# A change to a kernel

A Trainium2 kernel in raw Bass. Each change is traced through the code before it is run; then its result is given, and at the end why.

## The inputs

From the reference program:

~~~python
kernel_name = 'mk_prb_d1_jaxref_r8_dfd5ea'
_drawn_inputs = setup_inputs
def setup_inputs(seed: int=0):
    np.random.seed(seed)
    _w = jnp.asarray
    def _L0_attn_setup():
        import jax, jax.numpy as jnp
        import numpy as np
        NUM_HEADS = 16
        D_KV = 64
        NUM_BUCKETS = 32
        MAX_DISTANCE = 128
        def _relative_position_bucket(rel_pos, num_buckets=NUM_BUCKETS, max_distance=MAX_DISTANCE):
            nb = num_buckets // 2
            buckets = (rel_pos > 0).astype(jnp.int32) * nb
            rel = jnp.abs(rel_pos)
            max_exact = nb // 2
            is_small = rel < max_exact
            rel_if_large = max_exact + (jnp.log(jnp.maximum(rel, 1).astype(jnp.float32) / max_exact) / np.log(max_distance / max_exact) * (nb - max_exact)).astype(jnp.int32)
            rel_if_large = jnp.minimum(rel_if_large, nb - 1)
            return buckets + jnp.where(is_small, rel, rel_if_large)
        key = jax.random.key(seed)
        ks = jax.random.split(key, 6)
        B, S, D = (2, 256, 128)
        s = 1.0 / np.sqrt(D)
        return {'hidden_states': jax.random.normal(ks[0], (B, S, D), jnp.float32), 'Wq': jax.random.normal(ks[1], (D, NUM_HEADS * D_KV), jnp.float32) * s, 'Wk': jax.random.normal(ks[2], (D, NUM_HEADS * D_KV), jnp.float32) * s, 'Wv': jax.random.normal(ks[3], (D, NUM_HEADS * D_KV), jnp.float32) * s, 'Wo': jax.random.normal(ks[4], (NUM_HEADS * D_KV, D), jnp.float32) * s, 'rel_emb': jax.random.normal(ks[5], (NUM_BUCKETS, NUM_HEADS), jnp.float32)}
    _L0_attn_in = _L0_attn_setup()
    def _L0_ffn_setup():
        import jax, jax.numpy as jnp
        import numpy as np
        B, S, D, E, F = (2, 256, 128, 14, 256)
        key = jax.random.key(seed)
        k = jax.random.split(key, 4)
        h = jax.random.normal(k[0], (B, S, D), dtype=jnp.float32)
        router_w = jax.random.normal(k[1], (D, E), dtype=jnp.float32) * 0.02
        w1 = jax.random.uniform(k[2], (E, D, F), dtype=jnp.float32, minval=-1.0, maxval=1.0) * float(np.sqrt(6.0 / D))
        w2 = jax.random.uniform(k[3], (E, F, D), dtype=jnp.float32, minval=-1.0, maxval=1.0) * float(np.sqrt(6.0 / F))
        b1 = jnp.zeros((E, F), dtype=jnp.float32)
        b2 = jnp.zeros((E, D), dtype=jnp.float32)
        return {'h': h, 'router_w': router_w, 'w1': w1, 'b1': b1, 'w2': w2, 'b2': b2}
    _L0_ffn_in = _L0_ffn_setup()
    _d = {'L0_attn_hidden_states': _L0_attn_in['hidden_states'], 'L0_attn_Wq': _L0_attn_in['Wq'], 'L0_attn_Wk': _L0_attn_in['Wk'], 'L0_attn_Wv': _L0_attn_in['Wv'], 'L0_attn_Wo': _L0_attn_in['Wo'], 'L0_attn_rel_emb': _L0_attn_in['rel_emb'], 'L0_ffn_router_w': _L0_ffn_in['router_w'], 'L0_ffn_w1': _L0_ffn_in['w1'], 'L0_ffn_b1': _L0_ffn_in['b1'], 'L0_ffn_w2': _L0_ffn_in['w2'], 'L0_ffn_b2': _L0_ffn_in['b2']}
    _x0 = _d['L0_attn_hidden_states']
    _d['L0_attn_hidden_states'] = jax.random.normal(jax.random.fold_in(jax.random.key(seed), 1), (1, 2048, 128), dtype=_x0.dtype)
    del _x0
    return _d
def setup_inputs(seed=0):
    import zlib
    import numpy as np
    out = dict(_drawn_inputs(seed))
    spreads = {'L0_ffn_b1': (0.0, 0.8), 'L0_ffn_b2': (0.0, 0.8)}
    factors = {}
    for name, (base, spread) in spreads.items():
        noise = np.random.default_rng([zlib.crc32(name.encode()), seed]).standard_normal(out[name].shape)
        drawn = base * np.exp(spread * noise) if base else spread * noise
        out[name] = jnp.asarray(drawn.astype(out[name].dtype))
    for name, factor in factors.items():
        out[name] = (out[name] * factor).astype(out[name].dtype)
    return out
~~~

## The kernel

This version passes the check below. Parts that the changes do not touch are left out, as marked.

~~~python
from contextlib import ExitStack
import concourse.bass as bass
from concourse import mybir
F32 = mybir.dt.float32
F32R = mybir.dt.float32r
ALU = mybir.AluOpType
ACT = mybir.ActivationFunctionType
AX = mybir.AxisListType
P = 128
S = 2048
D = 128
H = 16
DH = 64
NB = 32
E = 14
F = 256
FH = F // P
T = S // P
QB = 512
CH = S // QB
TC = QB // P
PAIRS = H // 2
STEPS = T // 2
SLOT = CH * STEPS
RING = 2
FAR = 91
EPS = 1e-5
CREDIT = 2
LOW = -3.0e38
WE = 1280
WN = 512
TE = 1152
TN = 384
GW = WE + 2 * WN
PADS = 8
MT = (S + E * (P - 1)) // P
XG = -(-MT // TC)
IDENT, TRI, RANK, THR, TILES = GW, GW + P, GW + 2 * P, GW + 2 * P + E, GW + 2 * P + E + T
CW = TILES + MT
QK, VAL, MAX, MROW, OUT, SORTED = range(6)
DA = DH + 1
DO = D + 1
QK_STEPS = (0,3,6,9)
LOW_PLACE = 2
MROW_STEP = 29
SPLIT_BELOW = 100
OVER = 64
BUDGET = 3450
def near_windows(c, j):
    found = []
    for z in range(2):
        kt = 2 * j + z
        if -1 <= kt - TC * c <= TC:
            right = kt - TC * c >= 2
            lo, hi = (-FAR + 1, 2 * P) if right else (-P, P + FAR - 1)
            off = P * kt - QB * c
            a, b = max(0, lo + off), min(QB, hi + off)
            found.append((z, a, b, int(right), a - off + P))
    return found
def near_columns(c, j):
    return sum(b - a for _, a, b, _, _ in near_windows(c, j))
SPLIT = [(c, j) for c in range(CH) for j in range(STEPS)
         if near_columns(c, j) <= SPLIT_BELOW and (c, j) != (CH - 1, STEPS - 1)]
SPLITS = len(SPLIT)
def splits_to(c, j):
    return sum(1 for q in SPLIT if q <= (c, j))
MAX_ORDER = sorted(((t, b) for t in range(T) for b in range(CH)), key=lambda q: max(q[0] // TC, q[1]))
def slot_tasks(first):
    steps = [[[], [], [], []] for _ in range(SLOT)]
    load = [sum(b - a + OVER for _, a, b, _, _ in near_windows(*divmod((s + 1) % SLOT, STEPS))) +
            (2 * QB + OVER) * (divmod(s, STEPS) in SPLIT) for s in range(SLOT)]
    reserved = set()
    for c, s in enumerate(QK_STEPS):
        steps[s][0].append((QK, c))
        steps[s + 1][1].append((VAL, c))
        reserved |= {(s, 1), (s, 2), (s, 3), (s + 1, 0)}
        load[s + 1] += 2 * (QB + OVER) + QB // 2
        for half in range(2):
            s = (STEPS * (c + 1) + 2) % SLOT
            load[s] += 2 * (D + OVER) + 2 * OVER
            if not first:
                steps[s][2 + half].append((OUT, 2 * c + half))
    n = 0
    for s in range(MROW_STEP - 1):
        cap = 4 - (divmod(s - 1, STEPS) in SPLIT)
        for place in range(4):
            if sum(t[0] == MAX for q in steps[s] for t in q) < cap and n < CH * T and not steps[s][place] and (s, place) not in reserved and load[s] + QB + OVER <= BUDGET:
                t, b = MAX_ORDER[n]
                if s > QK_STEPS[max(t // TC, b)]:
                    steps[s][place].append((MAX, n))
                    load[s] += QB + OVER
                    n += 1
    assert n == CH * T
    steps[MROW_STEP][1].append((MROW, 0))
    return steps
FIRST_TASKS = slot_tasks(True)
TURN_TASKS = slot_tasks(False)
def final_tasks():
    steps = [[[t for t in place if t[0] == OUT] for place in step] for step in slot_tasks(False)]
    for m in range(XG):
        steps[10 + 2 * m][1].append((SORTED, m))
    return steps
def flat(steps):
    return [task for step in steps for place in step for task in place]
FINAL_TASKS = final_tasks()
PREP = len(flat(FIRST_TASKS))
TASKS = len(flat(TURN_TASKS))
OUTS = 2 * CH
def qk_done(tasks, m):
    return flat(tasks).index((QK, m)) + 1
NEAR_STEPS = [(c, j) for c in range(CH) for j in range(STEPS) if near_windows(c, j)]
NEARS = len(NEAR_STEPS)
def far_right(t, b):
    return QB * b - P * t >= 2 * P
def right_based(c, j):
    return 2 * j - TC * c >= 2
def build(nc, x, wq, wk, wv, wo, rel_emb, router_w, w1, b1, w2, b2, consts, out):
    ctx = ExitStack()
    with ctx:
        def sb(name, shape, dt=F32):
            return ctx.enter_context(nc.sbuf_tensor(name, shape, dt))
        def sem(name):
            return ctx.enter_context(nc.semaphore(name))
        g_dram = nc.dram_tensor("bias_by_distance", (H, GW), F32, kind="Internal").ap()
        emax_dram = nc.dram_tensor("max_tables", (H, P, TE), F32, kind="Internal").ap()
        enear_dram = nc.dram_tensor("near_tables", (2, H, P, TN), F32, kind="Internal").ap()
        xs_dram = nc.dram_tensor("sorted_tokens", (MT * P, D), F32, kind="Internal").ap()
        ys_dram = nc.dram_tensor("sorted_outputs", (MT * P, D), F32, kind="Internal").ap()
        ident = sb("ident", [P, P])
        relb = sb("relb", [NB, H])
        wv_sb = sb("wv_sb", [P, H * DH])
        wide = sb("wide", [P, max(S + GW, MT * P)])
        g_sb = wide[0:H, S:S + GW]
# ... lines 134 to 140 left out
        epst = sb("epst", [P, 1])
# ... lines 142 to 146 left out
        k_l1 = [sb(f"k_l1{p}", [P, S], F32R) for p in range(2)]
        v_sb = [sb(f"v_sb{p}", [P, T, DA]) for p in range(2)]
        v_h1 = [sb(f"v_h1{p}", [P, T, DA], F32R) for p in range(2)]
# ... lines 150 to 156 left out
        right_side = sb("right_side", [P, T, CH])
        mcol = sb("mcol", [P, T])
        wait_carrier = sb("wait_carrier", [P, T * CH])
        mrow = sb("mrow", [T, P], F32R)
        probs = [sb(f"probs{r}", [P, 2, QB]) for r in range(RING)]
# ... lines 162 to 165 left out
        wo_sb = sb("wo_sb", [DA, H + 1, DO])
        rw = sb("rw", [P, E])
        ones = sb("ones", [P, P])
# ... lines 169 to 173 left out
        less, expd, top, ranked, place, place2, over = (
            xs[:, :, :].rearrange("p j d -> p (j d)")[:, T * D + n * T * E:T * D + (n + 1) * T * E].rearrange(
                "p (a b) -> p a b", b=T if n == 6 else E) for n in range(7))
# ... lines 177 to 180 left out
        seen = [sb(f"seen{p}", [P, PADS + T, E]) for p in range(2)]
        ntiles = [sb(f"ntiles{p}", [P, PADS + E]) for p in range(2)]
# ... lines 183 to 189 left out
        zeros = sb("zeros", [P, D])
# ... lines 191 to 196 left out
        sc = [ctx.enter_context(nc.psum_tensor(f"sc{p}", [P, 2, QB], F32)) for p in range(2)]
        ob = [ctx.enter_context(nc.psum_tensor(f"ob{p}", [P, QB], F32)) for p in range(2)]
        mb = [ctx.enter_context(nc.psum_tensor(f"mb{p}", [P, QB], F32)) for p in range(2)]
# ... lines 200 to 204 left out
        fixed_set = sem("fixed_set")
# ... lines 206 to 211 left out
        g_ready = sem("g_ready")
        g_copied = sem("g_copied")
# ... lines 214 to 226 left out
        task_ready = sem("task_ready")
        task_done = sem("task_done")
# ... lines 229 to 244 left out
        h_done = sem("h_done")
        e_ready = sem("e_ready")
        e_copied = sem("e_copied")
        ys_out = sem("ys_out")
        gathered = [sem(f"gathered{c}") for c in range(CH)]
        y_done = sem("y_done")
        y_out = sem("y_out")
        def task_bank(hh, k):
            return mb[(PREP + TASKS * hh + k) % 2]
        def tasks_before(g):
            return PREP + TASKS * g
        block = ctx.enter_context(nc.Block())
        @block.sync
        def _(sp):
            def load_w(par, h):
                sp.dma_start(wqk[:, par, 0:DH], wq[:, bass.ds(h * DH, DH)]).then_inc(w_in[par], 16)
                sp.dma_start(wqk[:, par, DH:2 * DH], wk[:, bass.ds(h * DH, DH)]).then_inc(w_in[par], 16)
            def skewed(first, n, base, width):
                return bass.AP(tensor=g_dram.tensor, offset=first * GW + base + P, ap=[[GW, n], [-1, P], [1, width]])
            def load_emax(par, h):
                sp.dma_start(e_max[par][:, :], emax_dram[bass.ds(h, 1)].rearrange("a p c -> (a p) c")).then_inc(emax_in[par], 16)
            def load_enear(par, h):
                for v in range(2):
                    sp.dma_start(e_near[par][:, v, :],
                                 enear_dram[v, bass.ds(h, 1)].rearrange("a p c -> (a p) c")).then_inc(enear_in[par], 16)
            sp.dma_start(y[:, :, :], x[0].rearrange("(t p) d -> p t d", p=P)).then_inc(x_in, 16)
            sp.dma_start(ident[:, :], consts[:, IDENT:IDENT + P]).then_inc(consts_in, 16)
            sp.dma_start(masks[:, :], consts[0:NB, 0:GW]).then_inc(consts_in, 16)
            sp.dma_start(relb[:, :], rel_emb).then_inc(consts_in, 16)
            sp.dma_start(wv_sb[:, :], wv).then_inc(consts_in, 16)
            load_w(0, 0)
            load_w(1, 1)
# ... lines 277 to 281 left out
            sp.dma_start(b1_sb[:, :, :], b1.rearrange("e (f p) -> p e f", p=P),
                         allow_slow_non_contiguous=True).then_inc(biases_in, 16)
            sp.wait_ge(fixed_set, FIXED)
            sp.dma_start(wo_sb[0:DH, 1:H + 1, 0:D], wo.rearrange("(h k) d -> k h d", k=DH)).then_inc(wo_in, 16)
            sp.dma_start(xs_dram.rearrange("(j p) d -> p j d", p=P),
                         zeros[:, :].unsqueeze(1).to_broadcast([P, MT, D])).then_inc(zeros_out, 16)
            sp.wait_ge(g_copied, 5)
            sp.dma_start(g_dram, g_sb[:, :]).then_inc(g_out, 16)
            sp.wait_ge(g_out, 16)
            for lo, n in ((0, 2), (2, H - 2)):
# ... lines 292 to 300 left out
            def row_of_maxima(par, n):
                sp.wait_ge(task_done, n)
                sp.dma_start(q_m[par][DH:DH + 1, :].bitcast(F32), mrow[:, :].bitcast(F32)).then_inc(mrow_in, 16)
            row_of_maxima(0, PREP)
            def pair(i, last):
                for hh in range(2):
                    g = 2 * i + hh
                    sp.wait_ge(task_done, tasks_before(g))
                    if not last:
                        load_w(hh, g + 2)
# ... lines 311 to 313 left out
                    if not (last and hh):
                        sp.wait_ge(probs_used, RING + SLOT * g)
                        load_enear(1 - hh, g + 1)
                        if last:
# ... lines 318 to 324 left out
            def load_tile(u, n):
                e = sp.value_load(owner_i[0:1, bass.ds(n, 1)], min_val=0, max_val=E - 1)
                sp.dma_start(w1_sb[u][:, :], w1[bass.ds(e, 1)].rearrange("a d f -> (a d) f")).then_inc(tile_in[u], 16)
                sp.dma_start(w2_sb[u][:, :, :],
                             w2[bass.ds(e, 1)].rearrange("a (f p) d -> p (a f) d", p=P)).then_inc(tile_in[u], 16)
            def store_tiles(n, count):
                sp.wait_ge(e_copied, CREDIT + n + count)
                sp.dma_start(ys_dram[bass.ds(n * P, count * P), :].rearrange("(j p) d -> p j d", p=P),
                             xs[:, bass.ds(n, count), :]).then_inc(ys_out, 16)
# ... lines 334 to 343 left out
                load_tile(n % 4, n)
            n = 4 * (MT // 4 - 1)
            store_tiles(n, 4)
            store_tiles(n + 4, MT - n - 4)
            sp.wait_ge(y_done, T)
            sp.dma_start(out[0].rearrange("(t p) d -> p t d", p=P), y[:, :, :]).then_inc(y_out, 16)
            sp.wait_ge(y_out, 16)
        @block.gpsimd
        def _(pool):
            pool.wait_ge(zeros_out, 16)
            pool.wait_ge(slots_done, 1)
            for t in range(T):
                pool.indirect_dma_start(xs_dram, bass.IndirectOffsetOnAxis(ap=slot_u[:, t:t + 1], axis=0),
                                        xn[:, t, :], None).then_inc(scattered, 16)
            pool.wait_ge(ys_out, 16 * (MT // 4 + 1))
            for t in range(T):
                pool.indirect_dma_start(xn[:, t, :], None, ys_dram,
                                        bass.IndirectOffsetOnAxis(ap=slot_u[:, t:t + 1], axis=0)).then_inc(gathered[t // TC], 16)
        @block.tensor
        def _(pe):
            pe.wait_ge(consts_in, 64)
            for n in range(5):
                a, b = n * QB, min(GW, (n + 1) * QB)
                if n >= 2:
                    pe.wait_ge(g_copied, n - 1)
                pe.matmul(mb[n % 2][0:H, 0:b - a], relb[:, :], masks[:, a:b], start=True, stop=True).then_inc(g_ready, 1)
            for c in range(CH):
                pe.wait_ge(xn_done, TC * (c + 1))
                for t in range(TC):
                    mm = pe.transpose(sc[c // 2][:, c % 2, t * P:(t + 1) * P], xn[:, TC * c + t, :], ident[:, :])
                mm.then_inc(xt_ready, 1)
            pe.wait_ge(late_in, 80)
            pe.wait_ge(xt_copied, CH)
            for t in range(T):
                mm = pe.matmul(ob[0][:, t * E:(t + 1) * E], xnT[:, t * P:(t + 1) * P], rw[:, :], start=True, stop=True)
            mm.then_inc(logits_ready, 1)
            def prepare(par, kind, n, bank, wv_of_head, w_count, tasks_of, qk_before, m_count):
                if kind == QK:
                    if n == 0:
                        pe.wait_ge(w_in[par], w_count)
                    return pe.matmul(bank[:, :], wqk[:, par, :], xnT[:, n * QB:(n + 1) * QB], start=True, stop=True)
                if kind == VAL:
                    for t in range(TC):
                        tok = (TC * n + t) * P
                        mm = pe.matmul(bank[:, t * DH:(t + 1) * DH], xnT[:, tok:tok + P], wv_of_head,
                                       start=True, stop=True)
                    return mm
                if kind == MAX:
                    t, b = MAX_ORDER[n]
                    chunk = max(t // TC, b)
                    if n == 0 or chunk > max(MAX_ORDER[n - 1][0] // TC, MAX_ORDER[n - 1][1]):
                        pe.wait_ge(task_done, qk_before + qk_done(tasks_of, chunk))
                    return pe.matmul(bank[:, :], q_hl[par][:, t * P:(t + 1) * P],
                                     k_hh[par][:, b * QB:(b + 1) * QB], start=True, stop=True)
                pe.wait_ge(mcol_done, m_count)
                return pe.transpose(bank[0:T, 0:P], mcol[:, :], ident[:, :])
            def scores(par, c, j, z, step):
                kt = 2 * j + z
                pe.matmul(sc[step % 2][:, z, :], k_hh[par][:, kt * P:(kt + 1) * P],
                          q_hl[par][:, c * QB:(c + 1) * QB], start=True, stop=False)
                mm = pe.matmul(sc[step % 2][:, z, :], k_l1[par][0:DA, kt * P:(kt + 1) * P],
                               q_m[par][0:DA, c * QB:(c + 1) * QB], start=False, stop=True)
                if z:
                    mm.then_inc(scores_ready, 1)
            pe.wait_ge(hot_done, 1)
            pe.wait_ge(fixed_set, FIXED)
            hotv = hot[:, :, :].rearrange("p t e -> p (t e)")
            pe.matmul(ob[1][:, 0:T * E], tri[:, :], hotv, start=True, stop=True)
            pe.matmul(ob[1][:, T * E:2 * T * E], ones[:, :], hotv, start=True, stop=True).then_inc(prefix_ready, 1)
            pe.transpose(ob[0][:, 0:P], ident[:, :], ident[:, :]).then_inc(probs_used, RING - 1)
            pe.wait_ge(g_copied, 5)
            for k, (kind, n) in enumerate(flat(FIRST_TASKS)):
                if k >= 2:
                    pe.wait_ge(task_done, k - 1)
                prepare(0, kind, n, mb[k % 2], wv_sb[:, 0:DH], 32, FIRST_TASKS, 0, 1).then_inc(task_ready, 1)
            pe.wait_ge(mrow_in, 16)
            for z in range(2):
                scores(0, 0, 0, z, 0)
            pe.wait_ge(wo_in, 16)
            pe.wait_ge(slots_done, 1)
            pe.matmul(ob[1][0:DA, :], ones[:, 0:DA], ident[:, :].unsqueeze(1).to_broadcast([P, TC, P]),
                      start=True, stop=False)
            def values(par, c, j, n, g):
                r = (STEPS * c + j) % RING
                if j == 0:
                    pe.wait_ge(o_stored, CREDIT - 1 + CH * g + c)
                if (c, j) in SPLIT:
                    pe.wait_ge(p_lo_done, SPLITS * g + splits_to(c, j))
# ... lines 432 to 444 left out
            def project(m, w, bank):
                for t in range(2):
                    q = (2 * m + t) * P
                    mm = pe.matmul(bank[:, t * DO:(t + 1) * DO], o_sb[:, q:q + P], w, start=True, stop=True)
                return mm
            def pair(i, last):
                for hh in range(2):
# ... lines 452 to 454 left out
                    done = [0]
                    def tasks(s, place):
                        for kind, m in turn[s][place]:
                            k = done[0]
                            bank = task_bank(hh, k)
                            pe.wait_ge(task_done, tasks_before(g) + k - 1)
                            if kind == OUT:
                                pe.wait_ge(o_stored, CREDIT + CH * g + (m // 2 + 1) % CH)
                                head = g if m // 2 == CH - 1 else g + 1
                                w = wo_sb[:, bass.ds(head, 1), :].rearrange("p a d -> p (a d)")
# ... lines 465 to 470 left out
                            else:
                                wv_of_head = wv_sb[:, bass.ds((g + 1) * DH, DH)]
                                mm = prepare(1 - hh, kind, m, bank, wv_of_head, 32 * (i + 1 + hh),
                                             TURN_TASKS, tasks_before(g), g + 2)
                            mm.then_inc(task_ready, 1)
                            done[0] += 1
                    for s in range(SLOT):
# ... lines 478 to 498 left out
            values(1, CH - 1, STEPS - 1, SLOT * H - 1, H - 1)
            pe.wait_ge(o_stored, CREDIT + CH * H)
            for half in range(2):
                pe.wait_ge(task_done, LAST_TASK + half - 1)
                project(2 * (CH - 1) + half, wo_sb[:, H, :], mb[(LAST_TASK + half) % 2]).then_inc(task_ready, 1)
            pe.wait_ge(task_done, LAST_TASK + 2)
            def hidden(u, n, count):
                pe.wait_ge(tile_in[u], count)
                for f in range(FH):
                    mm = pe.matmul(sc[u % 2][:, 0, f * P:(f + 1) * P], w1_sb[u][:, f * P:(f + 1) * P],
                                   xsT[:, bass.ds(n * P, P)], start=True, stop=True)
                mm.then_inc(h_ready, 1)
            def outputs(u, n):
                e = pe.value_load(owner_i[0:1, bass.ds(n, 1)], min_val=0, max_val=E - 1)
                pe.wait_ge(h_done, n + 1)
                pe.wait_ge(e_copied, CREDIT - 1 + n)
                o = ob[u % 2][:, 0:D]
                pe.matmul(o, ones[0:1, :], b2_sb[:, bass.ds(e, 1), :].rearrange("p a d -> p (a d)"),
                          start=True, stop=False)
                for f in range(FH):
                    mm = pe.matmul(o, hid[u % 2][:, f, :], w2_sb[u][:, f, :], start=False, stop=(f == FH - 1))
                mm.then_inc(e_ready, 1)
# ... lines 521 to 524 left out
                for u in range(4):
                    hidden((u + 1) % 4, 4 * i + u + 1, 32 * (i + 1 + (u + 1) // 4))
                    outputs(u, 4 * i + u)
            outputs(0, MT - 1)
        @block.scalar
        def _(act):
            act.wait_ge(stat_done, T + 1)
            act.wait_ge(fixed_set, FIXED)
            act.activation(rstd[:, :], mv[:, :, 1], ACT.Sqrt, bias=epst[:, 0:1]).then_inc(std_done, 1)
            for c in range(CH):
                act.wait_ge(xt_ready, c + 1)
                act.activation(xnT[:, c * QB:(c + 1) * QB], sc[c // 2][:, c % 2, :], ACT.Copy).then_inc(xt_copied, 1)
            act.wait_ge(route, 2)
            act.activation(expd[:, :, :], less[:, :, :], ACT.Exp).then_inc(route_exp, 1)
            def parts(par, n, bank):
                cols = slice(n * QB, (n + 1) * QB)
                act.activation(q_m[par][0:DH, cols], bank[0:DH, :], ACT.Copy)
                act.activation(q_hl[par][0:DH, cols], bank[0:DH, :], ACT.Copy)
                act.activation(k_hh[par][DH:P, cols], bank[DH:P, :], ACT.Copy)
                act.activation(k_hh[par][0:DH, cols], bank[DH:P, :], ACT.Copy).then_inc(hi_done, 1)
            def high_values(par, n, bank):
                v = bank[:, 0:TC * DH].rearrange("p (t d) -> p t d", d=DH)
                act.activation(v_sb[par][:, TC * n:TC * (n + 1), 0:DH], v, ACT.Copy)
                act.activation(v_h1[par][:, TC * n:TC * (n + 1), 0:DH], v, ACT.Copy).then_inc(hi_done, 1)
            def high_probs(c, j, n):
                if (c, j) in SPLIT:
                    act.wait_ge(probs_used, n + RING - 1)
                    act.wait_ge(exp_done, CREDIT + n + 1)
                    r = (STEPS * c + j) % RING
                    act.activation(p_hi[r][:, :, :], probs[r][:, :, :], ACT.Copy).then_inc(p_hi_done, 1)
            def store(c, used):
                act.wait_ge(probs_used, used)
                act.activation(o_sb[:, c * QB:(c + 1) * QB], ob[c % 2][0:DA, :], ACT.Copy).then_inc(o_stored, 1)
            def exponentials(par, g, c, j, n, s):
                if near_windows(c, j):
                    act.wait_ge(near_added, NEARS * g + sum(1 for q in NEAR_STEPS if q <= (c, j)))
                else:
                    act.wait_ge(scores_ready, n + 1)
                before = STEPS * c + j - RING
                if before >= 0 and (before // STEPS, before % STEPS) in SPLIT:
                    act.wait_ge(p_lo_done, SPLITS * g + splits_to(before // STEPS, before % STEPS))
                else:
                    act.wait_ge(probs_used, n + RING - 1)
                bias = e_near[par][:, 0, 0:1] if right_based(c, j) else 0.0
                act.activation(probs[s % RING][:, :, :], sc[s % 2][:, :, :], ACT.Exp, bias=bias).then_inc(exp_done, 1)
            for k, (kind, m) in enumerate(flat(FIRST_TASKS)):
                if kind == QK:
                    act.wait_ge(task_ready, k + 1)
                    parts(0, m, mb[k % 2])
                if kind == VAL:
                    act.wait_ge(task_ready, k + 1)
                    high_values(0, m, mb[k % 2])
            act.activation(unread[:, 0:1], epst[:, 0:1], ACT.Exp).then_inc(exp_done, CREDIT)
            act.activation(unread[:, 2:3], epst[:, 0:1], ACT.Exp).then_inc(o_stored, CREDIT - 1)
            exponentials(0, 0, 0, 0, 0, 0)
            def pair(i, last):
                for hh in range(2):
                    g = 2 * i + hh
                    final = last and hh == 1
                    turn = FINAL_TASKS if final else TURN_TASKS
                    done = [0]
                    def tasks(s, place):
                        for kind, m in turn[s][place]:
                            if kind == QK:
                                act.wait_ge(task_ready, tasks_before(g) + done[0] + 1)
                                parts(1 - hh, m, task_bank(hh, done[0]))
                            if kind == VAL:
                                act.wait_ge(task_ready, tasks_before(g) + done[0] + 1)
                                high_values(1 - hh, m, task_bank(hh, done[0]))
                            done[0] += 1
# ... lines 595 to 612 left out
            def gelu(u, n):
                e = act.value_load(owner_i[0:1, bass.ds(n, 1)], min_val=0, max_val=E - 1)
                act.wait_ge(h_ready, n + 1)
                for f in range(FH):
                    a = act.activation(hid[u % 2][:, f, :], sc[u % 2][:, 0, f * P:(f + 1) * P], ACT.Gelu,
                                       bias=b1_sb[:, bass.ds(e, 1), f:f + 1].rearrange("p a f -> p (a f)"))
                a.then_inc(h_done, 1)
            with act.Fori(0, MT // 4) as i:
                for u in range(4):
                    gelu(u, 4 * i + u)
            for n in range(MT // 4 * 4, MT):
                gelu(n % 4, n)
        @block.vector
        def _(dve):
            for p in range(2):
                dve.memset(k_l1[p][DH:DA, :].bitcast(F32), 1.0).then_inc(fixed_set, 1)
                dve.memset(v_sb[p][:, :, DH:DA], 1.0).then_inc(fixed_set, 1)
                dve.memset(v_h1[p][:, :, DH:DA].bitcast(F32), 1.0).then_inc(fixed_set, 1)
            dve.memset(v_sb[1][:, :, 0:DH], 0.0).then_inc(fixed_set, 1)
            dve.memset(probs[RING - 1][:, :, :], 0.0).then_inc(fixed_set, 1)
            dve.memset(wo_sb[:, :, :], 0.0).then_inc(fixed_set, 1)
            dve.wait_ge(fixed_set, 9)
            dve.memset(wo_sb[DH:DA, :, D:DO], 1.0).then_inc(fixed_set, 1)
            dve.memset(right_side[:, :, :], 0.0).then_inc(fixed_set, 1)
            dve.wait_ge(fixed_set, 11)
            for b in range(CH):
                n = sum(1 for t in range(T) if far_right(t, b))
                if n:
                    dve.memset(right_side[:, 0:n, b:b + 1], 1.0).then_inc(fixed_set, 1)
            dve.memset(epst[:, :], EPS).then_inc(fixed_set, 1)
            dve.memset(ones[:, :], 1.0).then_inc(fixed_set, 1)
            dve.memset(zeros[:, :], 0.0).then_inc(fixed_set, 1)
            for p in range(2):
                dve.memset(seen[p][:, 0:PADS, :], 0.0).then_inc(fixed_set, 1)
                dve.memset(ntiles[p][:, 0:PADS], 0.0).then_inc(fixed_set, 1)
            def router():
                step = [0]
                def done(ins):
                    step[0] += 1
                    ins.then_inc(route, 1)
                def spread(ap):
                    return ap.unsqueeze(2).to_broadcast([P, T, E])
                dve.wait_ge(logits_ready, 1)
                dve.wait_ge(late_in, 80)
                lg = ob[0][:, 0:T * E].rearrange("p (t e) -> p t e", e=E)
                done(dve.tensor_reduce(lmax[:, :], lg, AX.X, ALU.max))
                dve.wait_ge(route, step[0])
                done(dve.tensor_tensor(less[:, :, :], lg, spread(lmax[:, :]), ALU.subtract))
                dve.wait_ge(route, step[0])
                done(dve.tensor_scalar(top[:, :, :], less[:, :, :], 0.0, None, ALU.is_ge))
                dve.wait_ge(route, step[0])
                done(dve.tensor_tensor(ranked[:, :, :], top[:, :, :], rank[:, :].unsqueeze(1).to_broadcast([P, T, E]),
                                       ALU.mult))
                dve.wait_ge(route, step[0])
                done(dve.tensor_reduce(best[:, :], ranked[:, :, :], AX.X, ALU.max))
                dve.wait_ge(route, step[0])
                dve.tensor_tensor(hot[:, :, :], ranked[:, :, :], spread(best[:, :]), ALU.is_equal).then_inc(hot_done, 1)
                dve.wait_ge(route_exp, 1)
                done(dve.tensor_reduce(total[:, :], expd[:, :, :], AX.X, ALU.add))
                dve.wait_ge(route, step[0])
                done(dve.reciprocal(gate[:, :], total[:, :]))
                dve.wait_ge(prefix_ready, 1)
                dve.wait_ge(fixed_set, FIXED)
                inside = ob[1][:, 0:T * E].rearrange("p (t e) -> p t e", e=E)
                done(dve.tensor_copy(seen[0][:, PADS:, :],
                                     ob[1][:, T * E:2 * T * E].rearrange("p (t e) -> p t e", e=E)))
                for d in range(4):
                    a, b, w = seen[d % 2], seen[(d + 1) % 2], 1 << d
                    dve.wait_ge(route, step[0])
                    done(dve.tensor_tensor(b[:, PADS:, :], a[:, PADS:, :], a[:, PADS - w:PADS + T - w, :], ALU.add))
                count = seen[0][:, PADS + T - 1, :]
                dve.wait_ge(route, step[0])
                done(dve.tensor_tensor(over[:, :, :], count.unsqueeze(2).to_broadcast([P, E, T]),
                                       thr[:, :].unsqueeze(1).to_broadcast([P, E, T]), ALU.is_gt))
                dve.wait_ge(route, step[0])
                done(dve.tensor_reduce(ntiles[0][:, PADS:], over[:, :, :], AX.X, ALU.add))
                for d in range(4):
                    a, b, w = ntiles[d % 2], ntiles[(d + 1) % 2], 1 << d
                    dve.wait_ge(route, step[0])
                    done(dve.tensor_tensor(b[:, PADS:], a[:, PADS:], a[:, PADS - w:PADS + E - w], ALU.add))
                dve.wait_ge(route, step[0])
                done(dve.tensor_scalar(base[:, :], ntiles[0][:, PADS - 1:PADS + E - 1], float(P), -1.0, ALU.mult, ALU.add))
                done(dve.tensor_tensor(place[:, :, :], inside, seen[0][:, PADS - 1:PADS + T - 1, :], ALU.add))
                dve.wait_ge(route, step[0])
                done(dve.tensor_tensor(place2[:, :, :], place[:, :, :], base[:, :].unsqueeze(1).to_broadcast([P, T, E]),
                                       ALU.add))
                dve.wait_ge(route, step[0])
                dve.wait_ge(hot_done, 1)
                done(dve.tensor_tensor(place[:, :, :], place2[:, :, :], hot[:, :, :], ALU.mult))
                dve.wait_ge(route, step[0])
                done(dve.tensor_reduce(slotf[:, :], place[:, :, :], AX.X, ALU.add))
                dve.wait_ge(route, step[0])
                dve.tensor_copy(slot_u[:, :], slotf[:, :]).then_inc(slots_done, 1)
                done(dve.tensor_tensor(before_j[:, :, :], ntiles[0][:, PADS:].unsqueeze(1).to_broadcast([P, MT, E]),
                                       tnum[:, :].unsqueeze(2).to_broadcast([P, MT, E]), ALU.is_le))
                dve.wait_ge(route, step[0])
                done(dve.tensor_reduce(owner[:, :], before_j[:, :, :], AX.X, ALU.add))
                dve.wait_ge(route, step[0])
                done(dve.tensor_scalar(owner2[:, :], owner[:, :], float(E - 1), None, ALU.min))
                dve.wait_ge(route, step[0])
                dve.tensor_copy(owner_i[:, :], owner2[:, :]).then_inc(owners_done, 1)
                dve.memset(unread[:, 1:2], 0.0).then_inc(e_copied, CREDIT)
# ... lines 715 to 718 left out
                dve.wait_ge(stat_done, T)
                a = dve.bn_aggr(mv[:, t, :], stats[:, t, :])
            a.then_inc(stat_done, 1)
            dve.wait_ge(std_done, 1)
            dve.reciprocal(rstd[:, :], rstd[:, :]).then_inc(rstd_done, 1)
            dve.wait_ge(rstd_done, 1)
            for t in range(T):
                dve.tensor_scalar(xn[:, t, :], y[:, t, :], mv[:, t, 0:1], rstd[:, t:t + 1],
                                  ALU.subtract, ALU.mult).then_inc(xn_done, 1)
            for n in range(5):
                a, b = n * QB, min(GW, (n + 1) * QB)
                dve.wait_ge(g_ready, n + 1)
                dve.tensor_copy(g_sb[:, a:b], mb[n % 2][0:H, 0:b - a]).then_inc(g_copied, 1)
            router()
            def task(par, kind, m, number, bank, hi_before, head, e_count, outs):
                dve.wait_ge(task_ready, number + 1)
                if kind == QK:
                    cols = slice(m * QB, (m + 1) * QB)
                    dve.wait_ge(hi_done, hi_before + 2 * m + 1)
                    dve.tensor_tensor(q_hl[par][DH:P, cols], bank[0:DH, :], q_m[par][0:DH, cols].bitcast(F32), ALU.subtract)
                    dve.tensor_tensor(k_l1[par][0:DH, cols], bank[DH:P, :], k_hh[par][DH:P, cols].bitcast(F32),
                                      ALU.subtract).then_inc(task_done, 1)
                elif kind == SORTED:
                    n = min(TC * (m + 1), MT) - TC * m
                    dve.tensor_copy(xsT[:, QB * m:QB * m + n * P], bank[:, 0:n * P]).then_inc(task_done, 1)
                elif kind == VAL:
                    tiles = slice(TC * m, TC * (m + 1))
                    v = bank[:, 0:TC * DH].rearrange("p (t d) -> p t d", d=DH)
                    dve.wait_ge(hi_done, hi_before + 2 * m + 2)
                    dve.tensor_tensor(v_lo[par][:, tiles, :], v, v_h1[par][:, tiles, 0:DH].bitcast(F32),
                                      ALU.subtract).then_inc(task_done, 1)
                elif kind == MAX:
                    t, b = MAX_ORDER[m]
                    off = QB * b - P * t
                    if m == 0:
                        dve.wait_ge(emax_in[par], e_count)
                    slot = mx[:, t, b:b + 1]
                    if off <= -QB - P or far_right(t, b):
                        dve.tensor_reduce(slot, bank[:, :], AX.X, ALU.max).then_inc(task_done, 1)
                    else:
                        dve.memset(wait_carrier[:, m:m + 1], 0.0)
                        dve.tensor_tensor_reduce(bank[:, :], bank[:, :], e_max[par][:, off + QB:off + 2 * QB],
                                                 1.0, LOW, ALU.add, ALU.max, accum_out=slot).then_inc(task_done, 1)
                    if m == CH * T - 1:
                        dve.wait_ge(task_done, number + 1)
                        dve.scalar_tensor_tensor(out=mx_all[:, :, :], in0=right_side[:, :, :],
                                                 scalar=e_max[par][:, TE - 1:TE], in1=mx[:, :, :],
                                                 op0=ALU.mult, op1=ALU.add).then_inc(biased, 1)
                        dve.wait_ge(biased, head + 1)
                        dve.tensor_reduce(mcol[:, :], mx_all[:, :, :], AX.X, ALU.max).then_inc(mcol_done, 1)
                elif kind == MROW:
                    dve.wait_ge(mrow_in, 16 * head)
                    dve.tensor_scalar(mrow[:, :], bank[0:T, 0:P], -1.0, None, ALU.mult).then_inc(task_done, 1)
                else:
                    dve.wait_ge(task_done, number)
                    rows = bank[:, 0:2 * DO].rearrange("p (t d) -> p t d", d=DO)
                    dve.reciprocal(rden[:, :], rows[:, :, D]).then_inc(rden_done, 1)
                    dve.wait_ge(rden_done, outs)
                    for t in range(2):
                        tt = dve.scalar_tensor_tensor(out=y[:, 2 * m + t, :], in0=rows[:, t, 0:D], scalar=rden[:, t:t + 1],
                                                      in1=y[:, 2 * m + t, :], op0=ALU.mult, op1=ALU.add)
                    tt.then_inc(task_done, 1)
            for k, (kind, m) in enumerate(flat(FIRST_TASKS)):
                task(0, kind, m, k, mb[k % 2], 0, 0, 16, 0)
            def near(par, c, j, n, s, e_count):
                if not near_windows(c, j):
                    return
                dve.wait_ge(scores_ready, n + 1)
                if (c, j) == (0, 0):
                    dve.wait_ge(enear_in[par], e_count)
                for z, a, b, version, col in near_windows(c, j):
                    tt = dve.tensor_tensor(sc[s % 2][:, z, a:b], sc[s % 2][:, z, a:b],
                                           e_near[par][:, version, col:col + b - a], ALU.add)
                tt.then_inc(near_added, 1)
            near(0, 0, 0, 0, 0, 32)
            def low_place(turn, s):
                if turn[s][0] and turn[s][0][0][0] == QK:
                    return 0
                return LOW_PLACE
            def low_probs(c, j, g):
                if (c, j) in SPLIT:
                    r = (STEPS * c + j) % RING
                    dve.wait_ge(p_hi_done, SPLITS * g + splits_to(c, j))
                    dve.tensor_tensor(p_lo[r][:, :, :], probs[r][:, :, :], p_hi[r][:, :, :].bitcast(F32),
                                      ALU.subtract).then_inc(p_lo_done, 1)
            def pair(i, last):
                for hh in range(2):
# ... lines 806 to 808 left out
                    done, outs = [0], [0]
                    def tasks(s, place):
                        for kind, m in turn[s][place]:
                            outs[0] += kind == OUT
                            task(1 - hh, kind, m, tasks_before(g) + done[0], task_bank(hh, done[0]),
                                 2 * CH * (g + 1), g + 1, 16 * (i + 1 + hh), OUTS * g + outs[0])
                            done[0] += 1
# ... lines 816 to 832 left out
            def expert_tile(u, n):
                dve.wait_ge(e_ready, n + 1)
                dve.tensor_copy(xs[:, bass.ds(n, 1), :].rearrange("p a d -> p (a d)"),
                                ob[u % 2][:, 0:D]).then_inc(e_copied, 1)
# ... lines 837 to 845 left out
LAST_TASK = PREP + TASKS * (H - 1) + len(flat(FINAL_TASKS))
FIXED = 21
def constants():
    import numpy as np
    def bucket(rel):
        first = [0, 1, 2, 3, 4, 5, 6, 7, 8, 12, 16, 23, 32, 46, 64, FAR]
        half = NB // 2
        return half * (rel > 0) + int(np.searchsorted(first, abs(rel), side="right")) - 1
# ... lines 854 to 868 left out
_INS = ["L0_attn_hidden_states", "L0_attn_Wq", "L0_attn_Wk", "L0_attn_Wv", "L0_attn_Wo", "L0_attn_rel_emb",
        "L0_ffn_router_w", "L0_ffn_w1", "L0_ffn_b1", "L0_ffn_w2", "L0_ffn_b2"]
def kernel(**inputs):
# ... lines 872 to 876 left out
    for name in _INS + ["constants"]:
        a = constants() if name == "constants" else np.ascontiguousarray(inputs[name])
        arrays[f"in_{name}"] = a
        args.append(nc.dram_tensor(f"in_{name}", a.shape, mybir.dt.from_np(a.dtype), kind="ExternalInput").ap())
    out = nc.dram_tensor("out_0", (1, S, D), F32, kind="ExternalOutput").ap()
# ... lines 882 to 885 left out
~~~

## The check

Each version is built for the chip and then run in the instruction-level simulator with its race detector on. The run must end, and the outputs must be finite and agree with the reference within bounds. A version can fail by a data race, a semaphore race, a deadlock, NaN or inf, wrong values, a read of memory that it has not written, or a refusal by the build. The simulator fills memory that was never written with NaN and refuses most reads of bytes that still belong to an earlier tile.

## Change 1, to the kernel above

~~~diff
--- before.py
+++ after.py
@@ -65,7 +65,16 @@
 def splits_to(c, j):
     return sum(1 for q in SPLIT if q <= (c, j))
 MAX_ORDER = sorted(((t, b) for t in range(T) for b in range(CH)), key=lambda q: max(q[0] // TC, q[1]))
-def slot_tasks(first):
+def max_chunk(n):
+    return max(MAX_ORDER[n][0] // TC, MAX_ORDER[n][1])
+def first_tasks():
+    order = [(QK, 0), (VAL, 0)]
+    for c in range(CH):
+        if c + 1 < CH:
+            order += [(QK, c + 1), (VAL, c + 1)]
+        order += [(MAX, n) for n in range(CH * T) if max_chunk(n) == c]
+    return [[order + [(MROW, 0)]]]
+def slot_tasks():
     steps = [[[], [], [], []] for _ in range(SLOT)]
     load = [sum(b - a + OVER for _, a, b, _, _ in near_windows(*divmod((s + 1) % SLOT, STEPS))) +
             (2 * QB + OVER) * (divmod(s, STEPS) in SPLIT) for s in range(SLOT)]
@@ -78,25 +87,23 @@
         for half in range(2):
             s = (STEPS * (c + 1) + 2) % SLOT
             load[s] += 2 * (D + OVER) + 2 * OVER
-            if not first:
-                steps[s][2 + half].append((OUT, 2 * c + half))
+            steps[s][2 + half].append((OUT, 2 * c + half))
     n = 0
     for s in range(MROW_STEP - 1):
         cap = 4 - (divmod(s - 1, STEPS) in SPLIT)
         for place in range(4):
             if sum(t[0] == MAX for q in steps[s] for t in q) < cap and n < CH * T and not steps[s][place] and (s, place) not in reserved and load[s] + QB + OVER <= BUDGET:
-                t, b = MAX_ORDER[n]
-                if s > QK_STEPS[max(t // TC, b)]:
+                if s > QK_STEPS[max_chunk(n)]:
                     steps[s][place].append((MAX, n))
                     load[s] += QB + OVER
                     n += 1
     assert n == CH * T
     steps[MROW_STEP][1].append((MROW, 0))
     return steps
-FIRST_TASKS = slot_tasks(True)
-TURN_TASKS = slot_tasks(False)
+FIRST_TASKS = first_tasks()
+TURN_TASKS = slot_tasks()
 def final_tasks():
-    steps = [[[t for t in place if t[0] == OUT] for place in step] for step in slot_tasks(False)]
+    steps = [[[t for t in place if t[0] == OUT] for place in step] for step in slot_tasks()]
     for m in range(XG):
         steps[10 + 2 * m][1].append((SORTED, m))
     return steps
@@ -251,6 +258,7 @@
         y_out = sem("y_out")
         def task_bank(hh, k):
             return mb[(PREP + TASKS * hh + k) % 2]
+        first_banks = [mb[0], mb[1]] + [sc[p][:, z, :] for p in range(2) for z in range(2)]
         def tasks_before(g):
             return PREP + TASKS * g
         block = ctx.enter_context(nc.Block())
@@ -350,6 +358,31 @@
             sp.wait_ge(y_out, 16)
         @block.gpsimd
         def _(pool):
+            filled = [0]
+            def fill(ap, value):
+                if filled[0]:
+                    pool.wait_ge(fixed_set, filled[0])
+                pool.memset(ap, value).then_inc(fixed_set, 1)
+                filled[0] += 1
+            for p in range(2):
+                fill(k_l1[p][DH:DA, :].bitcast(F32), 1.0)
+                fill(v_sb[p][:, :, DH:DA], 1.0)
+                fill(v_h1[p][:, :, DH:DA].bitcast(F32), 1.0)
+            fill(v_sb[1][:, :, 0:DH], 0.0)
+            fill(probs[RING - 1][:, :, :], 0.0)
+            fill(wo_sb[:, :, :], 0.0)
+            fill(wo_sb[DH:DA, :, D:DO], 1.0)
+            fill(right_side[:, :, :], 0.0)
+            for b in range(CH):
+                n = sum(1 for t in range(T) if far_right(t, b))
+                if n:
+                    fill(right_side[:, 0:n, b:b + 1], 1.0)
+            fill(epst[:, :], EPS)
+            fill(ones[:, :], 1.0)
+            fill(zeros[:, :], 0.0)
+            for p in range(2):
+                fill(seen[p][:, 0:PADS, :], 0.0)
+                fill(ntiles[p][:, 0:PADS], 0.0)
             pool.wait_ge(zeros_out, 16)
             pool.wait_ge(slots_done, 1)
             for t in range(T):
@@ -390,8 +423,8 @@
                     return mm
                 if kind == MAX:
                     t, b = MAX_ORDER[n]
-                    chunk = max(t // TC, b)
-                    if n == 0 or chunk > max(MAX_ORDER[n - 1][0] // TC, MAX_ORDER[n - 1][1]):
+                    chunk = max_chunk(n)
+                    if n == 0 or chunk > max_chunk(n - 1):
                         pe.wait_ge(task_done, qk_before + qk_done(tasks_of, chunk))
                     return pe.matmul(bank[:, :], q_hl[par][:, t * P:(t + 1) * P],
                                      k_hh[par][:, b * QB:(b + 1) * QB], start=True, stop=True)
@@ -413,9 +446,9 @@
             pe.transpose(ob[0][:, 0:P], ident[:, :], ident[:, :]).then_inc(probs_used, RING - 1)
             pe.wait_ge(g_copied, 5)
             for k, (kind, n) in enumerate(flat(FIRST_TASKS)):
-                if k >= 2:
-                    pe.wait_ge(task_done, k - 1)
-                prepare(0, kind, n, mb[k % 2], wv_sb[:, 0:DH], 32, FIRST_TASKS, 0, 1).then_inc(task_ready, 1)
+                if k >= len(first_banks):
+                    pe.wait_ge(task_done, k + 1 - len(first_banks))
+                prepare(0, kind, n, first_banks[k % len(first_banks)], wv_sb[:, 0:DH], 32, FIRST_TASKS, 0, 1).then_inc(task_ready, 1)
             pe.wait_ge(mrow_in, 16)
             for z in range(2):
                 scores(0, 0, 0, z, 0)
@@ -531,6 +564,10 @@
             act.wait_ge(stat_done, T + 1)
             act.wait_ge(fixed_set, FIXED)
             act.activation(rstd[:, :], mv[:, :, 1], ACT.Sqrt, bias=epst[:, 0:1]).then_inc(std_done, 1)
+            for n in range(5):
+                a, b = n * QB, min(GW, (n + 1) * QB)
+                act.wait_ge(g_ready, n + 1)
+                act.activation(g_sb[:, a:b], mb[n % 2][0:H, 0:b - a], ACT.Copy).then_inc(g_copied, 1)
             for c in range(CH):
                 act.wait_ge(xt_ready, c + 1)
                 act.activation(xnT[:, c * QB:(c + 1) * QB], sc[c // 2][:, c % 2, :], ACT.Copy).then_inc(xt_copied, 1)
@@ -570,10 +607,10 @@
             for k, (kind, m) in enumerate(flat(FIRST_TASKS)):
                 if kind == QK:
                     act.wait_ge(task_ready, k + 1)
-                    parts(0, m, mb[k % 2])
+                    parts(0, m, first_banks[k % len(first_banks)])
                 if kind == VAL:
                     act.wait_ge(task_ready, k + 1)
-                    high_values(0, m, mb[k % 2])
+                    high_values(0, m, first_banks[k % len(first_banks)])
             act.activation(unread[:, 0:1], epst[:, 0:1], ACT.Exp).then_inc(exp_done, CREDIT)
             act.activation(unread[:, 2:3], epst[:, 0:1], ACT.Exp).then_inc(o_stored, CREDIT - 1)
             exponentials(0, 0, 0, 0, 0, 0)
@@ -624,27 +661,6 @@
                 gelu(n % 4, n)
         @block.vector
         def _(dve):
-            for p in range(2):
-                dve.memset(k_l1[p][DH:DA, :].bitcast(F32), 1.0).then_inc(fixed_set, 1)
-                dve.memset(v_sb[p][:, :, DH:DA], 1.0).then_inc(fixed_set, 1)
-                dve.memset(v_h1[p][:, :, DH:DA].bitcast(F32), 1.0).then_inc(fixed_set, 1)
-            dve.memset(v_sb[1][:, :, 0:DH], 0.0).then_inc(fixed_set, 1)
-            dve.memset(probs[RING - 1][:, :, :], 0.0).then_inc(fixed_set, 1)
-            dve.memset(wo_sb[:, :, :], 0.0).then_inc(fixed_set, 1)
-            dve.wait_ge(fixed_set, 9)
-            dve.memset(wo_sb[DH:DA, :, D:DO], 1.0).then_inc(fixed_set, 1)
-            dve.memset(right_side[:, :, :], 0.0).then_inc(fixed_set, 1)
-            dve.wait_ge(fixed_set, 11)
-            for b in range(CH):
-                n = sum(1 for t in range(T) if far_right(t, b))
-                if n:
-                    dve.memset(right_side[:, 0:n, b:b + 1], 1.0).then_inc(fixed_set, 1)
-            dve.memset(epst[:, :], EPS).then_inc(fixed_set, 1)
-            dve.memset(ones[:, :], 1.0).then_inc(fixed_set, 1)
-            dve.memset(zeros[:, :], 0.0).then_inc(fixed_set, 1)
-            for p in range(2):
-                dve.memset(seen[p][:, 0:PADS, :], 0.0).then_inc(fixed_set, 1)
-                dve.memset(ntiles[p][:, 0:PADS], 0.0).then_inc(fixed_set, 1)
             def router():
                 step = [0]
                 def done(ins):
@@ -725,10 +741,6 @@
             for t in range(T):
                 dve.tensor_scalar(xn[:, t, :], y[:, t, :], mv[:, t, 0:1], rstd[:, t:t + 1],
                                   ALU.subtract, ALU.mult).then_inc(xn_done, 1)
-            for n in range(5):
-                a, b = n * QB, min(GW, (n + 1) * QB)
-                dve.wait_ge(g_ready, n + 1)
-                dve.tensor_copy(g_sb[:, a:b], mb[n % 2][0:H, 0:b - a]).then_inc(g_copied, 1)
             router()
             def task(par, kind, m, number, bank, hi_before, head, e_count, outs):
                 dve.wait_ge(task_ready, number + 1)
@@ -779,7 +791,7 @@
                                                       in1=y[:, 2 * m + t, :], op0=ALU.mult, op1=ALU.add)
                     tt.then_inc(task_done, 1)
             for k, (kind, m) in enumerate(flat(FIRST_TASKS)):
-                task(0, kind, m, k, mb[k % 2], 0, 0, 16, 0)
+                task(0, kind, m, k, first_banks[k % len(first_banks)], 0, 0, 16, 0)
             def near(par, c, j, n, s, e_count):
                 if not near_windows(c, j):
                     return
~~~

### Trace

1. The hunks in order.
 - `max_chunk`, `first_tasks()`: a new prologue order as one flat list. `slot_tasks` loses its `first` argument.
 - `FIRST_TASKS`, `TURN_TASKS`, `final_tasks`: new callers.
 - `first_banks`: `mb[0]`, `mb[1]` and the four halves of `sc`.
 - Pool: the constant fills, through `fill`, on `fixed_set`.
 - PE `prepare`: renamed chunk arithmetic; the prologue loop waits by six banks.
 - ACT: five copies `mb` to `g_sb` on `g_ready`/`g_copied`; the prologue uses `first_banks`.
 - DVE: fills removed, `g_sb` copies removed, prologue tasks use `first_banks`.

2. Task counts. The order is QK0, VAL0, QK1, VAL1 (indices 0 to 3), four MAX of chunk 0 (4 to 7), QK2, VAL2 (8, 9), twelve MAX (10 to 21), QK3, VAL3 (22, 23), twenty MAX (24 to 43), twenty-eight MAX (44 to 71), MROW at 72. So PREP = 73, equal to the old 4+4+64+1. `flat` unwraps `[[order]]` as one step with one place. `MAX_ORDER` is sorted by chunk, so n still rises monotonically and n = 63 is the last MAX. TURN_TASKS keeps the old `False` branch: 81 tasks. `tasks_before`, `task_bank` parity and `LAST_TASK` do not move.

3. Does each MAX see finished operands? MAX 0 waits `qk_done` = 1; the first of chunk 1 waits 3; chunk 2 waits 9; chunk 3 waits 23. All are indices of QK plus one. The DVE QK task increments `task_done` only after `hi_done`, which ACT raises after writing `k_hh` and `q_hl`. The `hi_done` values are QK m at 2m+1 and VAL m at 2m+2; the new order QK0, VAL0, QK1, VAL1, ... yields 1, 2, 3, 4 on ACT. They agree.

4. Bank reuse. Tasks 0 to 5 run without a bank wait. Task 6 waits `task_done >= 1`, so task 0 is consumed; task 40 waits 35, so task 34 is consumed; task 72 waits 67, so task 66 is consumed. All three pairs share k mod 6. `task_done` covers the ACT readers too, because DVE waits on `hi_done` in QK and VAL. Each `sc[p][:, z, :]` is 512 fp32, the 2 KiB bank of the Trainium skill's PSUM page, so a running PE write is in a different bank from the reads of an older task. The operands are ordinary [128, 512] views, and `bank[DH:P, :]`, `bank[:, 0:TC * DH]` and `bank[0:T, 0:P]` fit them.

5. Could `sc` still hold transposed tokens when task 2 writes it? ACT reads those with `xt_copied` increments, and PE passes `pe.wait_ge(xt_copied, CH)` before the logits, earlier than the prologue loop. For tasks 0 and 1, `pe.wait_ge(g_copied, 5)` stands before the loop and protects `mb`. Both closed.

6. Handing `sc` on to attention. `scores(0, 0, 0, z, 0)` follows `pe.wait_ge(mrow_in, 16)`. That DMA is issued after `sp.wait_ge(task_done, n)` with n = 73, so every reader of all six banks is finished, `sc[1]` included for step 1. In pair 0, task 0 uses `mb[73 % 2]` = `mb[1]`, last used by task 67, and waits for 72. Task 1 uses `mb[0]`, last held by MROW at index 72 (72 mod 6 = 0), and waits for 73. Exact.

7. Fills on Pool. Count: six in the first loop, then `v_sb[1]`, `probs`, `wo_sb` = 9, the `wo_sb` corner and `right_side` = 11, far columns for b = 1, 2, 3 = 14 (b = 0 has none), `epst`, `ones`, `zeros` = 17, four pads = 21. This is FIXED. Every fill after the first waits for all earlier ones, so the overlapping `wo_sb` and `right_side` writes are ordered even across the cores, which the Trainium skill's GPSIMD page says program order would not do. Only one increment is outstanding at a time, so no wait can be met by differing increments. All targets are SBUF, legal for Pool, and the F32R rows are filled under the same F32 bitcast.

8. Readers that lost DVE program order. `right_side`, `seen` and `ntiles` pads are read by DVE. Is there a wait on DVE itself? `router()` has `dve.wait_ge(fixed_set, FIXED)` before the first write to `seen[0]` and before both scans; it runs before every `task`, so the `right_side` read in the last MAX follows it. `ones`, `k_l1`, `probs[1]` and `v_h1` on PE follow `pe.wait_ge(fixed_set, FIXED)`, before the `tri` matmul. ACT waits FIXED before `epst` and before any `v_sb` or `probs` write. SP waits FIXED before `wo_sb` and `zeros`. DVE's `k_l1[par][0:DH, cols]` touches other partitions than row 64. Nothing printed reads a filled region earlier.

9. `g_sb` on ACT. The PE matmuls: n = 2 waits `g_copied` 1, n = 3 waits 2, n = 4 waits 3, the release of the bank two back. ACT copies n after `g_ready` n+1; sizes are 512 four times, then 2304 capped by GW: 2304 − 2048 = 256. The ACT read of PSUM and write of SBUF partitions 0 to 15 are legal. SP's store still waits for 5.

10. Is there a cycle? ACT needs `stat_done` (DVE, from the input DMA) and `fixed_set` (Pool, which fills before its `zeros_out` wait). Then ACT emits `std_done`, drains the g matmuls, and reaches the transposes. DVE needs only `std_done` to make `xn`; PE then transposes, ACT copies, PE gives logits, DVE routes, ACT answers `route >= 2`. SP's table loads need `g_copied` 5 and feed `emax_in`, which DVE first needs at task 4. No edge returns. Part of SP's table code is left out (lines 292-300), but its trigger is unchanged.

11. What did DVE's former `g_ready` waits also order? Router temporaries in `xs` might share bytes with inputs of those matmuls; the layout lines are left out. Router starts with `logits_ready`, set by a later PE matmul, and the Trainium skill's tensor engine page has matmuls completing in program order. That order therefore survives. ACT's earlier writes into `g_sb` occupy `wide` from column S, and were already ordered against PE by `g_ready`.

12. Nothing found remains open. The riskiest new access is the prologue's use of the four `sc` banks, closed in front by `pe.wait_ge(xt_copied, CH)` and behind by `pe.wait_ge(mrow_in, 16)`; next is DVE's read of Pool-filled pads, closed by the `FIXED` wait in `router`. The remaining risk is in unprinted aliases. The forecast is a pass.

Verdict before the run: it passes the check (chance of passing: 91 in 100).

### Result

The version passed the check.

## Why change 1 passed

A near version failed with a data race:

~~~text
RaceCondition: Serialization hazard (Pool instruction with Q7 core 0 writing SBUF partitions 64-79 then Pool instruction with Q7 core 4 writing SBUF partitions 64-79): the earlier instruction is Pool instruction #5 and engine Pool is only synchronized with Pool instructions through #4 when the current instruction issues; two Q7 cores both reading, or both writing, the same 16 SBUF partitions at the same time can corrupt data and hang the Pool engine (seen on trn2 hardware). Make the Pool engine wait for the earlier instruction's completion before it issues the current one.
Earlier instruction:
[cut]
~~~

From that version to this one:

~~~diff
--- before.py
+++ after.py
@@ -359,25 +359,29 @@
         @block.gpsimd
         def _(pool):
+            filled = [0]
+            def fill(ap, value):
+                if filled[0]:
+                    pool.wait_ge(fixed_set, filled[0])
+                pool.memset(ap, value).then_inc(fixed_set, 1)
+                filled[0] += 1
             for p in range(2):
-                pool.memset(k_l1[p][DH:DA, :].bitcast(F32), 1.0).then_inc(fixed_set, 1)
-                pool.memset(v_sb[p][:, :, DH:DA], 1.0).then_inc(fixed_set, 1)
-                pool.memset(v_h1[p][:, :, DH:DA].bitcast(F32), 1.0).then_inc(fixed_set, 1)
-            pool.memset(v_sb[1][:, :, 0:DH], 0.0).then_inc(fixed_set, 1)
-            pool.memset(probs[RING - 1][:, :, :], 0.0).then_inc(fixed_set, 1)
-            pool.memset(wo_sb[:, :, :], 0.0).then_inc(fixed_set, 1)
-            pool.wait_ge(fixed_set, 9)
-            pool.memset(wo_sb[DH:DA, :, D:DO], 1.0).then_inc(fixed_set, 1)
-            pool.memset(right_side[:, :, :], 0.0).then_inc(fixed_set, 1)
-            pool.wait_ge(fixed_set, 11)
+                fill(k_l1[p][DH:DA, :].bitcast(F32), 1.0)
+                fill(v_sb[p][:, :, DH:DA], 1.0)
+                fill(v_h1[p][:, :, DH:DA].bitcast(F32), 1.0)
+            fill(v_sb[1][:, :, 0:DH], 0.0)
+            fill(probs[RING - 1][:, :, :], 0.0)
+            fill(wo_sb[:, :, :], 0.0)
+            fill(wo_sb[DH:DA, :, D:DO], 1.0)
+            fill(right_side[:, :, :], 0.0)
             for b in range(CH):
                 n = sum(1 for t in range(T) if far_right(t, b))
                 if n:
-                    pool.memset(right_side[:, 0:n, b:b + 1], 1.0).then_inc(fixed_set, 1)
-            pool.memset(epst[:, :], EPS).then_inc(fixed_set, 1)
-            pool.memset(ones[:, :], 1.0).then_inc(fixed_set, 1)
-            pool.memset(zeros[:, :], 0.0).then_inc(fixed_set, 1)
+                    fill(right_side[:, 0:n, b:b + 1], 1.0)
+            fill(epst[:, :], EPS)
+            fill(ones[:, :], 1.0)
+            fill(zeros[:, :], 0.0)
             for p in range(2):
-                pool.memset(seen[p][:, 0:PADS, :], 0.0).then_inc(fixed_set, 1)
-                pool.memset(ntiles[p][:, 0:PADS], 0.0).then_inc(fixed_set, 1)
+                fill(seen[p][:, 0:PADS, :], 0.0)
+                fill(ntiles[p][:, 0:PADS], 0.0)
             pool.wait_ge(zeros_out, 16)
             pool.wait_ge(slots_done, 1)
~~~

The easiest place to break was the move of the fills to Pool. `k_l1[p][DH:DA, :]` starts at partition 64. Q7 cores are counted from the operand's start, so there core 0 serves 64-79. `v_sb[p][:, :, DH:DA]` starts at 0, so in the next fill core 4 serves 64-79. The two fills touch different tensors, yet two cores write the same 16 partitions.

The message gives the deciding rule: Pool must wait for the earlier instruction's completion. Here `fill` does so with `pool.wait_ge(fixed_set, filled[0])` before every memset but the first.

The near version issued its first nine memsets with no wait between them; the only waits among its fills were `pool.wait_ge(fixed_set, 9)` and `pool.wait_ge(fixed_set, 11)`. Its message names core 0, then core 4, on 64-79, with Pool synchronized only through #4 when #5 was the earlier writer. The pair is likely the `k_l1[0]` fill, then the `v_sb[0]` fill; the message names no tensors.

On DVE the old fills had no Q7 cores, so this hazard did not exist there. Readers elsewhere stay safe: 21 increments meet `FIXED = 21`, and `router` waits `FIXED`. The chip was not run; the simulator pass does not settle it.

The trace in hindsight. The forecast was right. Step 7 decided it: "Every fill after the first waits for all earlier ones" is the needed order. Its reason was narrower than the real one. It spoke of "the overlapping `wo_sb` and `right_side` writes", and did not see that fills of different tensors also need the wait when one starts at partition 64. Step 12 therefore ranked the `sc` banks as the riskiest access, though the near version broke on the fills.

Recounted: PREP 73, TURN_TASKS 81, fills 21, MAX groups 4, 12, 20 and 28.

Step 10 leaned on left-out table loads and step 11 on a left-out layout. The pass shows no fault from either in the simulator.

To carry over. When consecutive fills move to Pool, compare the start partitions of their operands, not only their bytes. If one starts at 64 and the next at 0, different Q7 cores can write the same 16 partitions, and Pool must wait for the earlier fill's completion.
